# Causal linear attention, layer norms and routed mixture-of-experts feed-forward block

A Trainium2 kernel in raw Bass, and a series of changes to it. Each change is traced through the code, then its result is given.

The kernel runs 16 token tiles of 128 rows, four per batch, through causal linear attention, a residual add and a layer norm, then a top-k expert router, the shared and routed expert products and a second layer norm. Each engine has its own hand-written queue, and matching `slot` functions on TensorE, ScalarE, VectorE and GpSimd software-pipeline one tile per slot, with later tiles' projections and earlier batches' routing mixed in. The eight PSUM banks have fixed roles during the attention slots and are reused in the expert phase; in the slots `tbk` (bank 3) holds the transposed attention output in columns 0 to 127 and the output projection plus residual in columns 128 to 255. Order between engines, and between most dependent instructions on one engine, comes from counting semaphores, most of whose thresholds are computed from tile, batch and chunk indices. The expert phase streams weight chunks through four slots of `raw`, splits them into high and low parts, and accumulates into banks 0 to 3 before the final norm writes `yo`, which shares the bytes of `xtok`.

## The inputs

The reference program's inputs, by name, type and shape:

~~~text
L0_attn_x: float32 [4, 512, 128]
L0_attn_W_qkv: float32 [384, 128]
L0_attn_W_out: float32 [128, 128]
L0_ffn_gate_w: float32 [64, 128]
L0_ffn_gate_bias: float32 [64]
L0_ffn_Wg: float32 [64, 88, 128]
L0_ffn_Wu: float32 [64, 88, 128]
L0_ffn_Wd: float32 [64, 128, 88]
L0_ffn_Sg: float32 [176, 128]
L0_ffn_Su: float32 [176, 128]
L0_ffn_Sd: float32 [128, 176]
~~~

## The kernel

This version passes the check below.

~~~python
from contextlib import ExitStack
import concourse.bass as bass
from concourse import mybir
TOK, E = 2048, 128
BATCH, SEQ = 4, 512
HEADS, HD = 16, 8
P = 128
NT = TOK // P
TPB = SEQ // P
NE, INTER = 64, 88
SHARED = 2 * INTER
GROUPS, TOPK, TOPG = 8, 8, 4
GE = NE // GROUPS
RSCALE = 2.5
SC = -(-SHARED // P)
RPC = P // NE
RC = INTER // RPC
NCH = SC + RC
SLOTS = 4
ROUNDS = RC // SLOTS
QB = TOK // 512
HA = HD + 1
HP = HA * HD
THIRDS = ((0, 6), (6, 5), (11, 5))
CW = 3 * P
NONE = -3.0e38
C_CAUSAL = 0
C_BMASK = C_CAUSAL + P
C_IDENT = C_BMASK + HEADS * HA
C_END = C_IDENT + P
def build(nc, x_tok, x_t, w_qkv, w_out, gate_w, gate_bias, w_chunks, consts, out):
    f32 = mybir.dt.float32
    f32r = mybir.dt.float32r
    ALU = mybir.AluOpType
    ACT = mybir.ActivationFunctionType
    AX = mybir.AxisListType
    ds = bass.ds
    ctx = ExitStack()
    with ctx:
        def sb(name, shape, dt=f32):
            return ctx.enter_context(nc.sbuf_tensor(name, shape, dt))
        def sem(name):
            return ctx.enter_context(nc.semaphore(name))
        xtok = sb("xtok", [P, NT, E])
        xt = sb("xt", [P, 4, P])
        wqkv = sb("wqkv", [P, 3 * E])
        wo = sb("wo", [P, E])
        gw = sb("gw", [P, NE])
        bias = sb("bias", [P, NE])
        cst = sb("cst", [P, C_END])
        causal = cst[:, C_CAUSAL:C_CAUSAL + P]
        bmask = cst[:, C_BMASK:C_BMASK + HEADS * HA]
        ident = cst[:, C_IDENT:C_IDENT + P]
        ex = sb("ex", [P, 4, 2 * E])
        re = sb("re", [P, 4, 2 * E])
        fea = sb("fea", [P, 4, 2 * E])
        vaug = sb("vaug", [P, 4, HEADS, HA])
        pr = sb("pr", [P, 2, HEADS, HA, HD])
        qs = sb("qs", [P, 2, HEADS, HA, HD])
        hs = sb("hs", [P, 2, HEADS * HA, HD // 2])
        qt = sb("qt", [P, 2, P])
        num = sb("num", [P, 2, HEADS, HA])
        nsum = sb("nsum", [P, 2, HEADS, HA])
        sm = sb("sm", [P, 4, HEADS * HA])
        den = sb("den", [P, 2, HEADS])
        rden = sb("rden", [P, 2, HEADS])
        ao = sb("ao", [P, 2, E])
        aot = sb("aot", [P, 2, E])
        xa = sb("xa", [P, TPB, E])
        bns = sb("bns", [P, TPB, 6])
        st = sb("st", [P, TPB, 5])
        mean = sb("mean", [P, TPB])
        vare = sb("vare", [P, TPB])
        std = sb("std", [P, TPB])
        rstd = sb("rstd", [P, TPB])
        shift = sb("shift", [P, TPB])
        x1s = sb("x1s", [P, TPB, E])
        x1ts = sb("x1ts", [P, TPB * P])
        identr = sb("identr", [P, P], f32r)
        x1th = sb("x1th", [P, TOK], f32r)
        x1tl = sb("x1tl", [P, TOK], f32r)
        sc = sb("sc", [P, TPB, NE])
        sfc = sb("sfc", [P, TPB * GROUPS, GE])
        ta = sb("ta", [P, TPB * GROUPS, 4])
        tb = sb("tb", [P, TPB * GROUPS, 4])
        tc = sb("tc", [P, TPB * GROUPS, 2])
        td = sb("td", [P, TPB * GROUPS, 2])
        te = sb("te", [P, TPB * GROUPS, 2])
        tf = sb("tf", [P, TPB * GROUPS, 1])
        gs = sb("gs", [P, TPB, GROUPS])
        gtop = sb("gtop", [P, TPB, GROUPS])
        gtake = sb("gtake", [P, TPB, GROUPS])
        gleft = sb("gleft", [P, TPB, GROUPS])
        gm = sb("gm", [P, TPB * GROUPS])
        sg4 = sb("sg4", [P, TPB * GROUPS, GE])
        top = sb("top", [P, TPB, TOPK])
        left = sb("left", [P, TPB, NE])
        wt = sb("wt", [P, TPB, NE])
        wsum = sb("wsum", [P, 3, TPB])
        rwd = sb("rwd", [P, NT, NE, RPC])
        rt = sb("rt", [P, TOK])
        raw = sb("raw", [P, SLOTS, CW])
        wh = sb("wh", [P, SLOTS, CW], f32r)
        wl = sb("wl", [P, SLOTS, CW], f32r)
        ug = sb("ug", [P, 4, 512])
        hh = sb("hh", [P, 4, 512])
        hhi = sb("hhi", [P, 4, 512], f32r)
        hlo = sb("hlo", [P, 4, 512], f32r)
        osb = sb("osb", [P, QB, 512])
        bns2 = sb("bns2", [P, NT, 6])
        mv2 = sb("mv2", [P, NT, 2])
        vare2 = sb("vare2", [P, NT])
        std2 = sb("std2", [P, NT])
        rstd2 = sb("rstd2", [P, NT])
        shift2 = sb("shift2", [P, NT])
        yo = xtok
        bank = [ctx.enter_context(nc.psum_tensor(f"bank{i}", [P, 512], f32)) for i in range(8)]
        pj, sbk, ob, tbk = bank[0], bank[1], bank[2], bank[3]
        cum = bank[4:7]
        qtb = pj[:, 3 * E:3 * E + P]
        bbk = bank[7]
        tails = [bank[4], bank[5], bank[7], bank[6]]
        ou = bank[0:4]
        gbk = [bank[4], bank[7]]
        ubk = [bank[5], bank[6]]
        s_wqkv = sem("s_wqkv")
        s_cst = sem("s_cst")
        s_small = sem("s_small")
        s_xtok = sem("s_xtok")
        s_xt = [sem(f"s_xt{i}") for i in range(4)]
        s_ones = sem("s_ones")
        s_proj = sem("s_proj")
        s_ex = sem("s_ex")
        s_re = sem("s_re")
        s_fea = sem("s_fea")
        s_vev = sem("s_vev")
        s_pr = sem("s_pr")
        s_cum = sem("s_cum")
        s_qs = sem("s_qs")
        s_hs = sem("s_hs")
        s_num = sem("s_num")
        s_nsum = sem("s_nsum")
        s_qt = sem("s_qt")
        s_qte = sem("s_qte")
        s_o = sem("s_o")
        s_st = sem("s_st")
        s_sm = sem("s_sm")
        s_den = sem("s_den")
        s_rden = sem("s_rden")
        s_ao = sem("s_ao")
        s_aot = sem("s_aot")
        s_aote = sem("s_aote")
        s_y = sem("s_y")
        s_xa = sem("s_xa")
        s_bn = sem("s_bn")
        s_mv = sem("s_mv")
        s_vare = sem("s_vare")
        s_std = sem("s_std")
        s_rstd = sem("s_rstd")
        s_shift = sem("s_shift")
        s_x1 = sem("s_x1")
        s_x1t = sem("s_x1t")
        s_x1te = sem("s_x1te")
        s_x1h = sem("s_x1h")
        s_x1l = sem("s_x1l")
        s_lg = sem("s_lg")
        s_sig = sem("s_sig")
        s_sfc = sem("s_sfc")
        s_grp = sem("s_grp")
        s_rch = sem("s_rch")
        s_settled = sem("s_settled")
        s_rw = sem("s_rw")
        s_rtt = sem("s_rtt")
        s_idr = sem("s_idr")
        s_rte = sem("s_rte")
        s_raw = [sem(f"s_raw{i}") for i in range(SLOTS)]
        s_wh = sem("s_wh")
        s_wl = sem("s_wl")
        s_g = sem("s_g")
        s_u = sem("s_u")
        s_silu = sem("s_silu")
        s_ur = sem("s_ur")
        s_h = sem("s_h")
        s_hhi = sem("s_hhi")
        s_hlo = sem("s_hlo")
        s_d = sem("s_d")
        s_osb = [sem(f"s_osb{n}") for n in range(QB)]
        s_ot = sem("s_ot")
        s_bn2 = sem("s_bn2")
        s_mv2 = sem("s_mv2")
        s_va2 = sem("s_va2")
        s_sd2 = sem("s_sd2")
        s_rs2 = sem("s_rs2")
        s_sh2 = sem("s_sh2")
        s_yo = sem("s_yo")
        s_out = sem("s_out")
        FIRST, SECOND, INNER, LAST = range(4)
        STEPS = 13
        block = ctx.enter_context(nc.Block())
        @block.sync
        def _(sp):
            def load_x(t, b, c):
                sp.dma_start(xt[:, c, :], x_t[:, ds(t * P, P)]).then_inc(s_xt[c], 16)
            for c in range(3):
                load_x(c, 0, c)
            sp.dma_start(cst[:, :], consts).then_inc(s_cst, 16)
            load_x(3, 0, 3)
            sp.dma_start(wo[:, :], w_out).then_inc(s_small, 16)
            sp.dma_start(gw[:, :], gate_w).then_inc(s_small, 16)
            sp.dma_start(bias[:, :], gate_bias).then_inc(s_small, 16)
            sp.dma_start(xtok[:, :, :], x_tok).then_inc(s_xtok, 16)
            for ci in range(SLOTS):
                sp.dma_start(raw[:, ci, :], w_chunks[ci]).then_inc(s_raw[ci], 16)
            with sp.Fori(1, BATCH) as b:
                for c in range(4):
                    sp.wait_ge(s_proj, 4 * b + c - 3)
                    load_x(4 * b + c, b, c)
            def load_chunk(ci, k):
                sp.wait_ge(s_wh, ci - SLOTS + 1)
                sp.wait_ge(s_wl, ci - SLOTS + 1)
                sp.dma_start(raw[:, k, :], w_chunks[ds(ci, 1)].rearrange("a p n -> p (a n)"))\
                  .then_inc(s_raw[k], 16)
            with sp.Fori(1, NCH // SLOTS) as i:
                for k in range(SLOTS):
                    load_chunk(SLOTS * i + k, k)
            for k in range(NCH % SLOTS):
                load_chunk(NCH - NCH % SLOTS + k, k)
            for n in range(QB):
                sp.wait_ge(s_yo, 4 * (n + 1))
                sp.dma_start(out[:, 4 * n:4 * n + 4, :], yo[:, 4 * n:4 * n + 4, :]).then_inc(s_out, 16)
            sp.wait_ge(s_out, 16 * QB)
        @block.gpsimd
        def _(pool):
            for c in range(4):
                pool.memset(vaug[:, c, :, HD:HA], 1.0).then_inc(s_ones, 1)
            pool.sem_inc(s_x1l, 1)
            def outer(t, c, k):
                pool.wait_ge(s_fea, t + 1)
                pool.wait_ge(s_vev, t + 1)
                nc.gpsimd.tensor_tensor(
                    pr[:, k], fea[:, c, E:2 * E].rearrange("p (h d) -> p h d", h=HEADS).unsqueeze(2)
                    .to_broadcast([P, HEADS, HA, HD]),
                    vaug[:, c].unsqueeze(3).to_broadcast([P, HEADS, HA, HD]), ALU.mult).then_inc(s_pr, 1)
            def pairs(t, k):
                pool.wait_ge(s_qs, 3 * t + 3)
                v = qs[:, k].rearrange("p h a d -> p (h a) d")
                nc.gpsimd.tensor_tensor(hs[:, k], v[:, :, 0:HD // 2], v[:, :, HD // 2:HD], ALU.add)\
                    .then_inc(s_hs, 1)
            def finish(b):
                pool.wait_ge(s_x1te, b + 1)
                pool.wait_ge(s_x1h, b + 1)
                nc.gpsimd.tensor_tensor(x1tl[:, ds(512 * b, 512)], x1ts[:, :],
                                        x1th[:, ds(512 * b, 512)].bitcast(f32), ALU.subtract)\
                    .then_inc(s_x1l, 1)
            def biased(b):
                pool.wait_ge(s_sig, b + 1)
                nc.gpsimd.tensor_tensor(sfc[:, :, :].rearrange("p (t g) e -> p t (g e)", t=TPB), sc[:, :, :],
                                        bias[:, :].unsqueeze(1).to_broadcast([P, TPB, NE]), ALU.add)\
                    .then_inc(s_sfc, 1)
            def slot(b, c, kind):
                t = 4 * b + c
                if not (kind == LAST and c >= 2):
                    outer(t + 2, (c + 2) % 4, c % 2)
                if c == 3 and kind != FIRST:
                    biased(b - 1)
                if not (kind == LAST and c == 3):
                    pairs(t + 1, (c + 1) % 2)
                if c == 2 and kind != FIRST:
                    finish(b - 1)
            outer(0, 0, 0)
            outer(1, 1, 1)
            pairs(0, 0)
            pool.wait_ge(s_small, 48)
            for c in range(4):
                slot(0, c, FIRST)
            slot(1, 0, SECOND)
            with pool.Fori(1, BATCH - 1) as b:
                for c in (1, 2, 3):
                    slot(b, c, INNER)
                slot(b + 1, 0, INNER)
            for c in (1, 2, 3):
                slot(BATCH - 1, c, LAST)
            def split_weights(ci, k):
                pool.wait_ge(s_wh, ci + 1)
                nc.gpsimd.tensor_tensor(wl[:, k, :], raw[:, k, :], wh[:, k, :].bitcast(f32),
                                        ALU.subtract).then_inc(s_wl, 1)
            def chunk(ci, j, last=False):
                for n in range(QB):
                    if n == 1 and not last:
                        split_weights(ci + 1, (j + 1) % SLOTS)
                    pool.wait_ge(s_hhi, 4 * ci + n + 1)
                    nc.gpsimd.tensor_tensor(hlo[:, n, :], hh[:, n, :], hhi[:, n, :].bitcast(f32),
                                            ALU.subtract).then_inc(s_hlo, 1)
            split_weights(0, 0)
            finish(BATCH - 1)
            biased(BATCH - 1)
            for ci in range(SC):
                chunk(ci, ci)
            with pool.Fori(0, ROUNDS - 1) as i:
                for j in range(SC, SC + SLOTS):
                    chunk(SLOTS * i + j, j)
            for ci in range(NCH - SLOTS, NCH):
                chunk(ci, ci, ci == NCH - 1)
        @block.scalar
        def _(act):
            act.dma_start(wqkv[:, :], w_qkv).then_inc(s_wqkv, 16)
            act.wait_ge(s_ones, 4)
            def exps(t, c, queried=None):
                act.wait_ge(s_proj, t + 1)
                if queried is not None:
                    act.wait_ge(s_qt, queried)
                nc.scalar.activation(ex[:, c, :], pj[:, 0:2 * E], ACT.Exp).then_inc(s_ex, 1)
                nc.scalar.activation(re[:, c, :], pj[:, 0:2 * E], ACT.Relu).then_inc(s_re, 1)
                nc.scalar.activation(vaug[:, c, :, 0:HD],
                                     pj[:, 2 * E:3 * E].rearrange("p (h d) -> p h d", h=HEADS), ACT.Copy)\
                    .then_inc(s_vev, 1)
            def query(t, k):
                act.wait_ge(s_qt, t + 1)
                nc.scalar.activation(qt[:, k, :], qtb, ACT.Copy).then_inc(s_qte, 1)
            def out_transpose(t, k):
                act.wait_ge(s_aot, t + 1)
                nc.scalar.activation(aot[:, k, :], tbk[:, 0:P], ACT.Copy).then_inc(s_aote, 1)
            def residual(t, c):
                act.wait_ge(s_y, t + 1)
                nc.scalar.activation(xa[:, c, :], tbk[:, P:2 * P], ACT.Copy).then_inc(s_xa, 1)
            def deviation(b):
                act.wait_ge(s_vare, b + 1)
                nc.scalar.activation(std[:, :], vare[:, :], ACT.Sqrt).then_inc(s_std, 1)
            def normalise(b):
                act.wait_ge(s_shift, b + 1)
                for c in range(4):
                    nc.scalar.activation(x1s[:, c, :], xa[:, c, :], ACT.Identity, bias=shift[:, c:c + 1],
                                         scale=rstd[:, c:c + 1]).then_inc(s_x1, 1)
            def x1_transpose(b, src):
                act.wait_ge(s_x1t, b + 1)
                act.wait_ge(s_x1l, b + 1)
                nc.scalar.activation(x1ts[:, :], src[:, :], ACT.Copy).then_inc(s_x1te, 1)
                nc.scalar.activation(x1th[:, ds(512 * b, 512)], src[:, :], ACT.Copy).then_inc(s_x1h, 1)
            def scores(b, src):
                act.wait_ge(s_lg, b + 1)
                nc.scalar.activation(sc[:, :, :], src[:, 0:4 * NE].rearrange("p (c e) -> p c e", c=4), ACT.Sigmoid)\
                    .then_inc(s_sig, 1)
            def weights(b, src):
                act.wait_ge(s_rtt, b + 1)
                nc.scalar.activation(rt[:, ds(512 * b, 512)], src[:, :], ACT.Copy).then_inc(s_rte, 1)
            def slot(b, c, kind):
                t = 4 * b + c
                if not (kind == LAST):
                    exps(t + 3, (c + 3) % 4, t + 2)
                if not (kind == LAST and c == 3):
                    query(t + 1, (c + 1) % 2)
                if not (kind == FIRST and c == 0):
                    out_transpose(t - 1, (c + 1) % 2)
                if c == 1 and kind != FIRST:
                    normalise(b - 1)
                if c == 2 and kind != FIRST:
                    x1_transpose(b - 1, bbk)
                if c == 3 and kind != FIRST:
                    scores(b - 1, bbk)
                if c == 1 and kind != FIRST:
                    act.wait_ge(s_x1, 4 * b)
                if not (kind == FIRST and c == 0):
                    residual(t - 1, (c + 3) % 4)
                if c == 0 and kind != FIRST:
                    deviation(b - 1)
            exps(0, 0)
            exps(1, 1)
            exps(2, 2)
            query(0, 0)
            act.wait_ge(s_cst, 16)
            nc.scalar.activation(identr[:, :], ident, ACT.Copy).then_inc(s_idr, 1)
            for c in range(4):
                slot(0, c, FIRST)
            slot(1, 0, SECOND)
            with act.Fori(1, BATCH - 1) as b:
                for c in (1, 2, 3):
                    slot(b, c, INNER)
                slot(b + 1, 0, INNER)
            for c in (1, 2, 3):
                slot(BATCH - 1, c, LAST)
            act.wait_ge(s_raw[0], 16)
            nc.scalar.activation(wh[:, 0, :], raw[:, 0, :], ACT.Copy).then_inc(s_wh, 1)
            weights(0, bbk)
            out_transpose(NT - 1, 1)
            residual(NT - 1, 3)
            weights(1, bbk)
            deviation(BATCH - 1)
            normalise(BATCH - 1)
            def split_weights(ci, k, loaded):
                act.wait_ge(s_raw[k], loaded)
                nc.scalar.activation(wh[:, k, :], raw[:, k, :], ACT.Copy).then_inc(s_wh, 1)
            def upper(u, n):
                act.wait_ge(s_h, u + 1)
                nc.scalar.activation(hhi[:, n, :], hh[:, n, :], ACT.Copy).then_inc(s_hhi, 1)
            def chunk(ci, j, i, first=False, last=False, shared=False):
                for n in range(QB):
                    u = 4 * ci + n
                    act.wait_ge(s_g, u + 1)
                    silu = ug[:, n, :] if shared else gbk[n % 2][:, :]
                    nc.scalar.activation(silu, gbk[n % 2][:, :], ACT.Silu).then_inc(s_silu, 1)
                    if n == 0 and not last:
                        split_weights(ci + 1, (j + 1) % SLOTS, 16 * (i + (j + 1) // SLOTS + 1))
                    if not (first and n == 0):
                        upper(u - 1, (n + 3) % 4)
            x1_transpose(BATCH - 1, tbk)
            act.wait_ge(s_rch, STEPS * (BATCH - 2) + 9)
            scores(BATCH - 1, tbk)
            for ci in range(SC):
                chunk(ci, ci, 0, first=ci == 0, shared=True)
            weights(BATCH - 2, ubk[0])
            weights(BATCH - 1, ubk[1])
            with act.Fori(0, ROUNDS - 1) as i:
                for j in range(SC, SC + SLOTS):
                    chunk(SLOTS * i + j, j, i)
            for j in range(SC, SC + SLOTS):
                chunk(SLOTS * (ROUNDS - 1) + j, j, ROUNDS - 1, last=j == SC + SLOTS - 1)
            upper(4 * NCH - 1, 3)
            def sums_out(n):
                act.wait_ge(s_d, 4 * NCH - 3 + n)
                nc.scalar.activation(osb[:, n, :], ou[n][:, :], ACT.Copy).then_inc(s_osb[n], 1)
            sums_out(0)
            for n in range(QB):
                if n + 1 < QB:
                    sums_out(n + 1)
                act.wait_ge(s_va2, n + 1)
                nc.scalar.activation(std2[:, 4 * n:4 * n + 4], vare2[:, 4 * n:4 * n + 4], ACT.Sqrt)\
                    .then_inc(s_sd2, 1)
                act.wait_ge(s_sh2, n + 1)
                for t in range(4 * n, 4 * n + 4):
                    c = t % 4
                    nc.scalar.activation(yo[:, t, :], tails[n][:, P * c:P * c + P], ACT.Identity,
                                         bias=shift2[:, t:t + 1], scale=rstd2[:, t:t + 1]).then_inc(s_yo, 1)
        @block.vector
        def _(dve):
            V = nc.vector
            def elu(t, c):
                dve.wait_ge(s_re, t + 1)
                V.scalar_tensor_tensor(fea[:, c, :], ex[:, c, :], 1.0, re[:, c, :], ALU.min, ALU.add)\
                    .then_inc(s_fea, 1)
            def times_q(t, c, k, j):
                h0, m = THIRDS[j]
                dve.wait_ge(s_cum, 3 * t + j + 1)
                V.tensor_tensor(qs[:, k, h0:h0 + m],
                                cum[j][:, 0:HP * m].rearrange("p (h a d) -> p h a d", h=m, a=HA),
                                fea[:, c, HD * h0:HD * (h0 + m)].rearrange("p (h d) -> p h d", h=m)
                                .unsqueeze(2).to_broadcast([P, m, HA, HD]), ALU.mult).then_inc(s_qs, 1)
            def state(b, c):
                dve.wait_ge(s_st, 3 * b + c + 1)
                V.tensor_tensor(sm[:, c, :], sbk[:, 0:HEADS * HA], bmask, ALU.mult).then_inc(s_sm, 1)
            def total(t, k):
                dve.wait_ge(s_hs, t + 1)
                V.tensor_reduce(num[:, k].rearrange("p h a -> p (h a)"), hs[:, k], AX.X, ALU.add)\
                    .then_inc(s_num, 1)
            def with_state(t, b, c, k):
                dve.wait_ge(s_num, t + 1)
                if c:
                    dve.wait_ge(s_o, 3 * b + c)
                    V.tensor_tensor(nsum[:, k], ob[:, 0:HEADS * HA].rearrange("p (h a) -> p h a", h=HEADS),
                                    num[:, k], ALU.add).then_inc(s_nsum, 1)
            def denominator(b, c, k):
                if c:
                    dve.wait_ge(s_nsum, 3 * b + c)
                o = nsum[:, k] if c else num[:, k]
                V.tensor_scalar(den[:, k, :].unsqueeze(2), o[:, :, HD:HA], 1e-6, None, ALU.max).then_inc(s_den, 1)
            def reciprocal(t, k):
                dve.wait_ge(s_den, t + 1)
                V.reciprocal(rden[:, k, :], den[:, k, :]).then_inc(s_rden, 1)
            def divide(t, c, k):
                dve.wait_ge(s_rden, t + 1)
                o = nsum[:, k] if c else num[:, k]
                V.tensor_tensor(ao[:, k, :].rearrange("p (h d) -> p h d", h=HEADS), o[:, :, 0:HD],
                                rden[:, k, :].unsqueeze(2).to_broadcast([P, HEADS, HD]), ALU.mult)\
                    .then_inc(s_ao, 1)
            def statistics(t, c):
                dve.wait_ge(s_xa, t + 1)
                V.bn_stats(bns[:, c, :], xa[:, c, :]).then_inc(s_bn, 1)
            def variance(b):
                half = E // 2
                dve.wait_ge(s_bn, 4 * b + 4)
                V.tensor_tensor(st[:, :, 0:1], bns[:, :, 1:2], bns[:, :, 4:5], ALU.add).then_inc(s_mv, 1)
                V.tensor_tensor(st[:, :, 1:2], bns[:, :, 1:2], bns[:, :, 4:5], ALU.subtract).then_inc(s_mv, 1)
                V.tensor_tensor(st[:, :, 2:3], bns[:, :, 2:3], bns[:, :, 5:6], ALU.add).then_inc(s_mv, 1)
                dve.wait_ge(s_mv, 6 * b + 3)
                V.tensor_scalar(mean[:, :].unsqueeze(2), st[:, :, 0:1], 0.5, None, ALU.mult).then_inc(s_mv, 1)
                V.tensor_tensor(st[:, :, 3:4], st[:, :, 1:2], st[:, :, 1:2], ALU.mult).then_inc(s_mv, 1)
                V.tensor_scalar(st[:, :, 4:5], st[:, :, 2:3], 0.5 / half, 1e-5, ALU.mult, ALU.add).then_inc(s_mv, 1)
                dve.wait_ge(s_mv, 6 * b + 6)
                V.scalar_tensor_tensor(vare[:, :].unsqueeze(2), st[:, :, 3:4], 0.25, st[:, :, 4:5],
                                       ALU.mult, ALU.add).then_inc(s_vare, 1)
            def scale(b):
                dve.wait_ge(s_std, b + 1)
                V.reciprocal(rstd[:, :], std[:, :]).then_inc(s_rstd, 1)
            def shifts(b):
                dve.wait_ge(s_rstd, b + 1)
                V.scalar_tensor_tensor(shift[:, :], mean[:, :], -1.0, rstd[:, :], ALU.mult, ALU.mult)\
                    .then_inc(s_shift, 1)
            def add(ins):
                ins.then_inc(s_rch, 1)
            def settled(signal, value):
                dve.wait_ge(signal, value)
                dve.sem_inc(s_settled, 1)
            GSTEPS = 11
            def pairwise(out_, a, b_, op):
                V.tensor_tensor(out_, a, b_, op).then_inc(s_grp, 1)
            def group_1(b):
                dve.wait_ge(s_sfc, b + 1)
                pairwise(ta[:, :, :], sfc[:, :, 0:4], sfc[:, :, 4:8], ALU.max)
                pairwise(tb[:, :, :], sfc[:, :, 0:4], sfc[:, :, 4:8], ALU.min)
            def group_2(b):
                dve.wait_ge(s_grp, GSTEPS * b + 2)
                pairwise(tc[:, :, :], ta[:, :, 0:2], ta[:, :, 2:4], ALU.max)
                pairwise(td[:, :, :], ta[:, :, 0:2], ta[:, :, 2:4], ALU.min)
                pairwise(te[:, :, :], tb[:, :, 0:2], tb[:, :, 2:4], ALU.max)
            def group_3(b):
                dve.wait_ge(s_grp, GSTEPS * b + 5)
                pairwise(te[:, :, :], te[:, :, :], td[:, :, :], ALU.max)
                pairwise(ta[:, :, 0:1], tc[:, :, 0:1], tc[:, :, 1:2], ALU.max)
                pairwise(tb[:, :, 0:1], tc[:, :, 0:1], tc[:, :, 1:2], ALU.min)
            def group_4(b):
                dve.wait_ge(s_grp, GSTEPS * b + 8)
                pairwise(tf[:, :, :], te[:, :, 0:1], te[:, :, 1:2], ALU.max)
            def group_5(b):
                dve.wait_ge(s_grp, GSTEPS * b + 9)
                pairwise(tb[:, :, 0:1], tb[:, :, 0:1], tf[:, :, :], ALU.max)
            def group_6(b):
                dve.wait_ge(s_grp, GSTEPS * b + 10)
                pairwise(gs[:, :, :].rearrange("p t g -> p (t g)").unsqueeze(2), ta[:, :, 0:1], tb[:, :, 0:1], ALU.add)
            def route_1(b):
                settled(s_grp, GSTEPS * b + GSTEPS)
                for c in range(TPB):
                    last = V.max(gtop[:, c, :], gs[:, c, :])
                add(last)
            def route_2(b):
                dve.wait_ge(s_rch, STEPS * b + 1)
                add(V.tensor_copy(gtake[:, :, 0:TOPG], gtop[:, :, 0:TOPG]))
            def route_3(b):
                settled(s_rch, STEPS * b + 2)
                for c in range(TPB):
                    last = V.match_replace(gleft[:, c, :], gtake[:, c, :], gs[:, c, :], NONE)
                add(last)
            def route_4(b):
                dve.wait_ge(s_rch, STEPS * b + 3)
                add(V.tensor_scalar(gm[:, :], gleft[:, :, :].rearrange("p t g -> p (t g)"), NONE, None, ALU.is_equal))
            def route_5(b):
                dve.wait_ge(s_rch, STEPS * b + 4)
                add(V.tensor_tensor(sg4[:, :, :], sfc[:, :, :],
                                    gm[:, :].unsqueeze(2).to_broadcast([P, TPB * GROUPS, GE]), ALU.mult))
            def route_6(b):
                dve.wait_ge(s_rch, STEPS * b + 5)
                add(V.tensor_scalar(sg4[:, :, :], sg4[:, :, :], 0.0, None, ALU.add))
            sview = sg4[:, :, :].rearrange("p (t g) e -> p t (g e)", t=TPB)
            def route_7(b):
                settled(s_rch, STEPS * b + 6)
                for c in range(TPB):
                    last = V.max(top[:, c, :], sview[:, c, :])
                add(last)
            def route_8(b):
                settled(s_rch, STEPS * b + 7)
                for c in range(TPB):
                    last = V.match_replace(left[:, c, :], top[:, c, :], sview[:, c, :], NONE)
                add(last)
            def route_9(b):
                dve.wait_ge(s_rch, STEPS * b + 8)
                add(V.scalar_tensor_tensor(wt[:, :, :], left[:, :, :], NONE, sc[:, :, :], ALU.is_equal, ALU.mult))
            def route_10(b):
                dve.wait_ge(s_rch, STEPS * b + 9)
                add(V.tensor_reduce(wsum[:, 0, :], wt[:, :, :], AX.X, ALU.add))
            def route_11(b):
                dve.wait_ge(s_rch, STEPS * b + 10)
                add(V.tensor_scalar(wsum[:, 1, :], wsum[:, 0, :], 1e-20, None, ALU.add))
            def route_12(b):
                dve.wait_ge(s_rch, STEPS * b + 11)
                add(V.reciprocal(wsum[:, 2, :], wsum[:, 1, :]))
            def route_13(b):
                dve.wait_ge(s_rch, STEPS * b + 12)
                add(V.scalar_tensor_tensor(wt[:, :, :], wt[:, :, :], RSCALE,
                                           wsum[:, 2, :].unsqueeze(2).to_broadcast([P, TPB, NE]),
                                           ALU.mult, ALU.mult))
            def route_14(b):
                dve.wait_ge(s_rch, STEPS * b + 13)
                V.tensor_copy(rwd[:, ds(TPB * b, TPB), :, :], wt[:, :, :].unsqueeze(3).to_broadcast([P, TPB, NE, RPC]))\
                    .then_inc(s_rw, 1)
            def slot(b, c, kind):
                t = 4 * b + c
                k, c1, k1 = c % 2, (c + 1) % 4, (c + 1) % 2
                norm = kind != FIRST
                groups = c == 3 and norm
                experts = c == 0 and kind == INNER
                running = not (kind == LAST and c == 3)
                if not (kind == LAST and c >= 2):
                    elu(t + 2, (c + 2) % 4)
                total(t, k)
                if c < 3:
                    state(b, c)
                if c == 1 and norm:
                    scale(b - 1)
                if experts:
                    route_3(b - 2)
                with_state(t, b, c, k)
                if c == 1 and norm:
                    shifts(b - 1)
                if experts:
                    route_4(b - 2)
                if running:
                    times_q(t + 1, c1, k1, 0)
                if experts:
                    route_5(b - 2)
                denominator(b, c, k)
                if running:
                    times_q(t + 1, c1, k1, 1)
                if experts:
                    route_6(b - 2)
                reciprocal(t, k)
                if running:
                    times_q(t + 1, c1, k1, 2)
                if experts:
                    route_7(b - 2)
                divide(t, c, k)
                if experts:
                    route_8(b - 2)
                if groups:
                    group_1(b - 1)
                    group_2(b - 1)
                if experts:
                    route_9(b - 2)
                if not (kind == FIRST and c == 0):
                    statistics(t - 1, (c + 3) % 4)
                if groups:
                    group_3(b - 1)
                    group_4(b - 1)
                    group_5(b - 1)
                if c == 0 and norm:
                    variance(b - 1)
                if experts:
                    route_10(b - 2)
                    route_11(b - 2)
                    route_12(b - 2)
                    route_13(b - 2)
                    route_14(b - 2)
                if groups:
                    group_6(b - 1)
                    route_1(b - 1)
                    route_2(b - 1)
            V.memset(gtake[:, :, TOPG:GROUPS], -NONE)
            elu(0, 0)
            elu(1, 1)
            for j in range(3):
                times_q(0, 0, 0, j)
            dve.wait_ge(s_cst, 16)
            for c in range(4):
                slot(0, c, FIRST)
            slot(1, 0, SECOND)
            with dve.Fori(1, BATCH - 1) as b:
                for c in (1, 2, 3):
                    slot(b, c, INNER)
                slot(b + 1, 0, INNER)
            for c in (1, 2, 3):
                slot(BATCH - 1, c, LAST)
            before, last = BATCH - 2, BATCH - 1
            route_3(before)
            statistics(NT - 1, 3)
            route_4(before)
            variance(last)
            route_5(before)
            route_6(before)
            route_7(before)
            scale(last)
            route_8(before)
            shifts(last)
            route_9(before)
            route_10(before)
            route_11(before)
            route_12(before)
            route_13(before)
            route_14(before)
            def shared_unit(u):
                n = u % 4
                dve.wait_ge(s_silu, u + 1)
                dve.wait_ge(s_u, u + 1)
                V.tensor_tensor(hh[:, n, :], ubk[n % 2][:, :], ug[:, n, :], ALU.mult).then_inc(s_h, 1)
            shared_unit(0)
            group_1(last)
            group_2(last)
            shared_unit(1)
            group_3(last)
            group_4(last)
            group_5(last)
            group_6(last)
            shared_unit(2)
            route_1(last)
            route_2(last)
            route_3(last)
            route_4(last)
            shared_unit(3)
            route_5(last)
            route_6(last)
            route_7(last)
            shared_unit(4)
            route_8(last)
            route_9(last)
            route_10(last)
            shared_unit(5)
            route_11(last)
            route_12(last)
            route_13(last)
            route_14(last)
            for u in range(6, 4 * SC):
                shared_unit(u)
            def chunk(ci):
                for n in range(QB):
                    u = 4 * ci + n
                    dve.wait_ge(s_u, u + 1)
                    V.tensor_tensor(ug[:, n, :], ubk[n % 2][:, :], rt[:, 512 * n:512 * n + 512], ALU.mult)\
                        .then_inc(s_ur, 1)
                    dve.wait_ge(s_ur, u + 1 - 4 * SC)
                    dve.wait_ge(s_silu, u + 1)
                    V.tensor_tensor(hh[:, n, :], gbk[n % 2][:, :], ug[:, n, :], ALU.mult).then_inc(s_h, 1)
            dve.wait_ge(s_rte, BATCH)
            with dve.Fori(0, ROUNDS) as i:
                for j in range(SC, SC + SLOTS):
                    chunk(SLOTS * i + j)
            for n in range(QB):
                q = slice(4 * n, 4 * n + 4)
                dve.wait_ge(s_ot, n + 1)
                for t in range(4 * n, 4 * n + 4):
                    c = t % 4
                    V.bn_stats(bns2[:, t, :], tails[n][:, P * c:P * c + P]).then_inc(s_bn2, 1)
                for t in range(4 * n, 4 * n + 4):
                    dve.wait_ge(s_bn2, t + 1)
                    V.bn_aggr(mv2[:, t, :], bns2[:, t, :]).then_inc(s_mv2, 1)
                dve.wait_ge(s_mv2, 4 * n + 4)
                V.tensor_scalar(vare2[:, q].unsqueeze(2), mv2[:, q, 1:2], 1e-5, None, ALU.add).then_inc(s_va2, 1)
                dve.wait_ge(s_sd2, n + 1)
                V.reciprocal(rstd2[:, q], std2[:, q]).then_inc(s_rs2, 1)
                dve.wait_ge(s_rs2, n + 1)
                V.scalar_tensor_tensor(shift2[:, q].unsqueeze(2), mv2[:, q, 0:1], -1.0, rstd2[:, q].unsqueeze(2),
                                       ALU.mult, ALU.mult).then_inc(s_sh2, 1)
        @block.tensor
        def _(pe):
            mm = nc.tensor.matmul
            def project(t, c, nth, first, t_query=None):
                pe.wait_ge(s_xt[c], 16 * nth)
                if not first:
                    pe.wait_ge(s_vev, t)
                if t_query is not None:
                    pe.wait_ge(s_qte, t_query)
                mm(pj[:, 0:3 * E], xt[:, c, :], wqkv[:, :], start=True, stop=True).then_inc(s_proj, 1)
            def query(t, c):
                pe.wait_ge(s_fea, t + 1)
                nc.tensor.transpose(qtb, fea[:, c, 0:E], ident).then_inc(s_qt, 1)
            def running(t, k, j, first=False):
                h0, m = THIRDS[j]
                if j == 0:
                    pe.wait_ge(s_pr, t + 1)
                if not first:
                    pe.wait_ge(s_qs, 3 * t + j - 2)
                mm(cum[j][:, 0:HP * m], causal, pr[:, k, h0:h0 + m].rearrange("p h a d -> p (h a d)"),
                   start=True, stop=True).then_inc(s_cum, 1)
            def sums(b, c, first):
                t = 4 * b + c
                if c:
                    pe.wait_ge(s_qte, t + 1)
                    pe.wait_ge(s_sm, 3 * b + c)
                    if not (first and c == 1):
                        pe.wait_ge(s_nsum, 3 * b + c - 1)
                    mm(ob[:, 0:HEADS * HA], qt[:, c % 2, :], sm[:, c - 1, :], start=True, stop=True)\
                        .then_inc(s_o, 1)
                if c < 3:
                    if c == 0 and not first:
                        pe.wait_ge(s_sm, 3 * b)
                    elif c == 0:
                        pe.wait_ge(s_vev, t + 1)
                        pe.wait_ge(s_fea, t + 1)
                    mm(sbk[:, 0:HEADS * HA], fea[:, c, E:2 * E],
                       vaug[:, c].rearrange("p h a -> p (h a)"), start=(c == 0), stop=True,
                       skip_group_check=True).then_inc(s_st, 1)
            def out_transpose(t, k, first=False):
                pe.wait_ge(s_ao, t + 1)
                if not first:
                    pe.wait_ge(s_xa, t)
                nc.tensor.transpose(tbk[:, 0:P], ao[:, k, :], ident).then_inc(s_aot, 1)
            def output(t, k):
                pe.wait_ge(s_aote, t + 1)
                mm(tbk[:, P:2 * P], ident, xtok[:, ds(t, 1), :].rearrange("p a e -> p (a e)"), start=True, stop=False)
                mm(tbk[:, P:2 * P], aot[:, k, :], wo[:, :], start=False, stop=True).then_inc(s_y, 1)
            def x1_transpose(b, dst):
                pe.wait_ge(s_x1, 4 * b + 4)
                for c in range(4):
                    last = nc.tensor.transpose(dst[:, P * c:P * c + P], x1s[:, c, :], ident)
                last.then_inc(s_x1t, 1)
            def logits(b, dst):
                pe.wait_ge(s_x1te, b + 1)
                pe.wait_ge(s_x1h, b + 1)
                for c in range(4):
                    last = mm(dst[:, NE * c:NE * c + NE], x1ts[:, P * c:P * c + P], gw[:, :], start=True, stop=True)
                last.then_inc(s_lg, 1)
            def weights(b, dst):
                pe.wait_ge(s_rw, b + 1)
                for c in range(4):
                    last = nc.tensor.transpose(dst[:, P * c:P * c + P],
                                               rwd[:, TPB * b + c].rearrange("p e r -> p (e r)"), ident)
                last.then_inc(s_rtt, 1)
            def slot(b, c, kind):
                t = 4 * b + c
                if kind != LAST:
                    project(t + 3, (c + 3) % 4, b + 1 + (c >= 1), False, t + 1)
                if not (kind == LAST and c == 3):
                    if kind == LAST:
                        pe.wait_ge(s_vev, NT)
                        pe.wait_ge(s_qte, t + 1)
                    query(t + 1, (c + 1) % 4)
                sums(b, c, kind == FIRST)
                if not (kind == LAST and c == 3):
                    running(t + 1, (c + 1) % 2, 0)
                    running(t + 1, (c + 1) % 2, 1)
                if not (kind == FIRST and c == 0):
                    out_transpose(t - 1, (c + 1) % 2, kind == FIRST and c == 1)
                if c == 2 and kind != FIRST:
                    x1_transpose(b - 1, bbk)
                if not (kind == LAST and c == 3):
                    running(t + 1, (c + 1) % 2, 2)
                if not (kind == FIRST and c == 0):
                    output(t - 1, (c + 1) % 2)
                if c == 2 and kind != FIRST:
                    logits(b - 1, bbk)
            pe.wait_ge(s_wqkv, 16)
            project(0, 0, 1, True)
            project(1, 1, 1, False)
            project(2, 2, 1, False)
            pe.wait_ge(s_cst, 16)
            pe.wait_ge(s_vev, 3)
            query(0, 0)
            for j in range(3):
                running(0, 0, j, True)
            pe.wait_ge(s_small, 48)
            pe.wait_ge(s_xtok, 16)
            for c in range(4):
                slot(0, c, FIRST)
            slot(1, 0, SECOND)
            with pe.Fori(1, BATCH - 1) as b:
                for c in (1, 2, 3):
                    slot(b, c, INNER)
                slot(b + 1, 0, INNER)
            for c in (1, 2, 3):
                slot(BATCH - 1, c, LAST)
            def product(dst, k, col, hi, lo, start, stop):
                mm(dst, wh[:, k, col:col + P], hi, start=start, stop=False, skip_group_check=True)
                mm(dst, wh[:, k, col:col + P], lo, start=False, stop=False, skip_group_check=True)
                return mm(dst, wl[:, k, col:col + P], hi, start=False, stop=stop, skip_group_check=True)
            def down(u, k, n):
                pe.wait_ge(s_hlo, u + 1)
                product(ou[n][:, :], k, 2 * P, hhi[:, n, :], hlo[:, n, :], False, True).then_inc(s_d, 1)
            LAG = 3
            def gate_up(u, k, n):
                xs = slice(512 * n, 512 * n + 512)
                product(gbk[n % 2][:, :], k, 0, x1th[:, xs], x1tl[:, xs], True, True).then_inc(s_g, 1)
                product(ubk[n % 2][:, :], k, P, x1th[:, xs], x1tl[:, xs], True, True).then_inc(s_u, 1)
            def residual(n):
                xs = slice(512 * n, 512 * n + 512)
                if n == 0:
                    pe.wait_ge(s_idr, 1)
                    pe.wait_ge(s_vev, NT)
                elif n == 1:
                    pe.wait_ge(s_sm, 3 * BATCH)
                elif n == 2:
                    pe.wait_ge(s_nsum, 3 * BATCH)
                else:
                    pe.wait_ge(s_sig, BATCH)
                mm(ou[n][:, :], identr[:, :], x1th[:, xs], start=True, stop=False, skip_group_check=True)
                mm(ou[n][:, :], identr[:, :], x1tl[:, xs], start=False, stop=False, skip_group_check=True)
            def chunk(ci, j, n0=0):
                pe.wait_ge(s_wh, ci + 1)
                pe.wait_ge(s_wl, ci + 1)
                for n in range(n0, QB):
                    u = 4 * ci + n
                    if j == 0 and n == 3:
                        residual(3)
                    pe.wait_ge(s_h, u - 1)
                    gate_up(u, j % SLOTS, n)
                    if 4 * j + n >= LAG:
                        down(u - LAG, (4 * j + n - LAG) // 4 % SLOTS, (n - LAG) % 4)
            pe.wait_ge(s_qs, 3 * NT)
            pe.wait_ge(s_qte, NT)
            pe.wait_ge(s_wl, 1)
            gate_up(0, 0, 0)
            pe.wait_ge(s_sig, BATCH - 1)
            weights(0, bbk)
            out_transpose(NT - 1, 1)
            residual(0)
            output(NT - 1, 1)
            residual(1)
            residual(2)
            pe.wait_ge(s_rte, 1)
            weights(1, bbk)
            pe.wait_ge(s_rte, 2)
            gate_up(1, 0, 1)
            x1_transpose(BATCH - 1, tbk)
            logits(BATCH - 1, tbk)
            pe.wait_ge(s_x1l, BATCH + 1)
            chunk(0, 0, 2)
            chunk(1, 1)
            pe.wait_ge(s_h, 4 * SC)
            weights(BATCH - 2, ubk[0])
            weights(BATCH - 1, ubk[1])
            pe.wait_ge(s_rte, BATCH)
            with pe.Fori(0, ROUNDS) as i:
                for j in range(SC, SC + SLOTS):
                    chunk(SLOTS * i + j, j)
            def tail(n, hidden):
                pe.wait_ge(s_osb[n], 1)
                pe.wait_ge(s_h, hidden)
                for c in range(4):
                    last = nc.tensor.transpose(tails[n][:, P * c:P * c + P], osb[:, n, P * c:P * c + P], ident)
                last.then_inc(s_ot, 1)
            down(4 * NCH - 3, 1, 1)
            tail(0, 4 * NCH - 1)
            down(4 * NCH - 2, 1, 2)
            tail(1, 4 * NCH - 1)
            down(4 * NCH - 1, 1, 3)
            tail(2, 4 * NCH)
            tail(3, 4 * NCH)
def layouts(L0_attn_x, L0_attn_W_qkv, L0_attn_W_out, L0_ffn_gate_w, L0_ffn_gate_bias, L0_ffn_Wg, L0_ffn_Wu,
            L0_ffn_Wd, L0_ffn_Sg, L0_ffn_Su, L0_ffn_Sd):
    import numpy as np
    x = np.asarray(L0_attn_x).reshape(TOK, E)
    chunks = np.zeros((NCH, P, CW), np.float32)
    def rows_to_columns(w, first, count, at):
        full = np.zeros((count * P, E), np.float32)
        full[:w.shape[0]] = w
        chunks[first:first + count, :, at:at + P] = full.reshape(count, P, E).transpose(0, 2, 1)
    rows_to_columns(np.asarray(L0_ffn_Sg), 0, SC, 0)
    rows_to_columns(np.asarray(L0_ffn_Su), 0, SC, P)
    for w, at in ((L0_ffn_Wg, 0), (L0_ffn_Wu, P)):
        by_chunk = np.asarray(w).reshape(NE, RC, RPC, E).transpose(1, 3, 0, 2)
        chunks[SC:, :, at:at + P] = by_chunk.reshape(RC, E, P)
    sd = np.zeros((SC * P, E), np.float32)
    sd[:SHARED] = np.asarray(L0_ffn_Sd).T
    chunks[0:SC, :, 2 * P:3 * P] = sd.reshape(SC, P, E)
    by_chunk = np.asarray(L0_ffn_Wd).reshape(NE, E, RC, RPC).transpose(2, 0, 3, 1)
    chunks[SC:, :, 2 * P:3 * P] = by_chunk.reshape(RC, P, E)
    cst = np.zeros((P, C_END), np.float32)
    p = np.arange(P)
    scale = float(HD) ** -0.5
    cst[:, C_CAUSAL:C_CAUSAL + P] = (p[:, None] <= p[None, :]) * scale
    cst[:, C_BMASK:C_BMASK + HEADS * HA] = (p[:, None] // HD == np.arange(HEADS * HA)[None, :] // HA) * scale
    cst[:, C_IDENT:C_IDENT + P] = p[:, None] == p[None, :]
    return {
        "x_tok": np.ascontiguousarray(x.reshape(NT, P, E).transpose(1, 0, 2)),
        "x_t": np.ascontiguousarray(x.T),
        "w_qkv": np.ascontiguousarray(np.asarray(L0_attn_W_qkv).T),
        "w_out": np.ascontiguousarray(np.asarray(L0_attn_W_out).T),
        "gate_w": np.ascontiguousarray(np.asarray(L0_ffn_gate_w).T),
        "gate_bias": np.ascontiguousarray(np.broadcast_to(np.asarray(L0_ffn_gate_bias)[None, :], (P, NE))),
        "w_chunks": chunks,
        "consts": cst,
    }
def kernel(**inputs):
    import concourse.bacc as _bacc
    from concourse.bass_utils import run_bass_kernel_spmd as _run
    nc = _bacc.Bacc("TRN2", target_bir_lowering=False, num_devices=1)
    arrays, args = {}, []
    for name, a in layouts(**inputs).items():
        arrays[f"in_{name}"] = a
        args.append(nc.dram_tensor(f"in_{name}", a.shape, mybir.dt.from_np(a.dtype), kind="ExternalInput").ap())
    o = nc.dram_tensor("out_x", (BATCH, SEQ, E), mybir.dt.float32, kind="ExternalOutput").ap()
    build(nc, *args, o.rearrange("b (j p) e -> p (b j) e", p=P))
    r = _run(nc, [arrays], core_ids=[0])
    return r.results[0]["out_x"]
~~~

## The check

Each version is built for the chip and then run in the instruction-level simulator with its race detector on. The run must end, and the outputs must be finite and agree with the reference within bounds. A version can fail by a data race (a PSUM bank conflict among them), a semaphore race, a deadlock, NaN or inf, wrong values, a read of memory that it has not written, or a refusal by the build. The simulator fills memory that was never written with NaN and refuses most reads of bytes that still belong to an earlier tile.

## Change 1, to the kernel above

~~~diff
--- before.py
+++ after.py
@@ -833,7 +833,6 @@
             for j in range(3):
                 running(0, 0, j, True)
             pe.wait_ge(s_small, 48)
-            pe.wait_ge(s_xtok, 16)
             for c in range(4):
                 slot(0, c, FIRST)
             slot(1, 0, SECOND)
~~~

The change removes the TensorE wait `pe.wait_ge(s_xtok, 16)` that stood ahead of the first `slot` call, so no engine waits on `s_xtok` any more. Two things are to be checked: whether the `x_tok` DMA has landed in `xtok` before `output` first reads it, and whether ScalarE's writes of `yo`, which shares the bytes of `xtok`, are ordered after that DMA.

`output` first reads `xtok` for tile 0, in `slot(0, 1, FIRST)`. That slot opens with `project` for tile 4, whose `pe.wait_ge(s_xt[c], 16 * nth)` is `s_xt[0]` at 32. The second 16 comes from `load_x` of tile 4, which SP issues in the first trip of `sp.Fori(1, BATCH)`, behind the `x_tok` DMA on the same queue. The Trainium skill's DMA page says that a 128-partition copy uses all 16 engines, that each consumes its ring in order, and that each engine's increment lands only after every earlier write from that engine. A count of 32 therefore means that all 16 engines have landed their share of `xtok`.

ScalarE writes `yo` only in its closing loop. Long before, `exps` for tile 4 waits for `s_proj` at 5, posted by the matmul that TensorE issues after the `s_xt[0]` wait, so the DMA has landed by then. The last reader of `xtok`, `output(NT - 1, 1)`, posts `s_y` 16, and `residual(NT - 1, 3)` waits for it. Both orders hold without `s_xtok`.

Verdict: it passes the check.

Result: the version passed the check.

## Change 2, to the kernel above

~~~diff
--- before.py
+++ after.py
@@ -778,11 +778,12 @@
                 pe.wait_ge(s_ao, t + 1)
                 if not first:
                     pe.wait_ge(s_xa, t)
+                mm(tbk[:, P:2 * P], ident, xtok[:, ds(t, 1), :].rearrange("p a e -> p (a e)"),
+                   start=True, stop=False, skip_group_check=True)
                 nc.tensor.transpose(tbk[:, 0:P], ao[:, k, :], ident).then_inc(s_aot, 1)
             def output(t, k):
                 pe.wait_ge(s_aote, t + 1)
-                mm(tbk[:, P:2 * P], ident, xtok[:, ds(t, 1), :].rearrange("p a e -> p (a e)"), start=True, stop=False)
-                mm(tbk[:, P:2 * P], aot[:, k, :], wo[:, :], start=False, stop=True).then_inc(s_y, 1)
+                mm(tbk[:, P:2 * P], aot[:, k, :], wo[:, :], start=False, stop=True, skip_group_check=True).then_inc(s_y, 1)
             def x1_transpose(b, dst):
                 pe.wait_ge(s_x1, 4 * b + 4)
                 for c in range(4):
~~~

The change moves the `xtok` matmul from `output` to `out_transpose`, ahead of the transpose into `tbk[:, 0:P]`, and sets `skip_group_check=True` on both residual matmuls. Two things are to be checked: whether the moved write follows ScalarE's read of the previous tile's `tbk[:, P:2 * P]`, and whether the `aot` matmul still accumulates onto the `xtok` product after that transpose.

ScalarE's `residual` for tile t - 1 reads `tbk[:, P:2 * P]` and brings `s_xa` to t. The moved matmul of tile t stands behind `pe.wait_ge(s_xa, t)`. ScalarE's read of `tbk[:, 0:P]` for tile t - 1 was awaited through `s_aote` in the preceding `output`. Tile 0 has no predecessor in this bank. The first place holds.

The bank now receives, in order, the `xtok` matmul with `start=True` into columns 128 to 255, the transpose into columns 0 to 127, and the `aot` matmul with `start=False` into columns 128 to 255. The transpose is a matmul group of its own and carries the first flag. The Trainium skill's PSUM page says that this flag clears the written bits of the whole 2 KiB bank in the quadrants written, whichever columns are named, and leaves the data.

All 128 partitions are written, so the bits over the `xtok` product are cleared. The `aot` matmul finds them clear and overwrites where it should add. `residual` copies attention output alone into `xa`; the input is lost from every tile, and the norm, routing and output follow from wrong values.

Verdict: it gives wrong values.

Result: the version gave wrong values.

~~~text
output 0 (4, 512, 128): relative error 1.329e+00 (under 2e-2 is asked for); farthest at (1, 502, 71): -3.602015972137451 for 2.6457529067993164
~~~

## Change 3, on top of change 1

~~~diff
--- before.py
+++ after.py
@@ -357,8 +357,6 @@
                     x1_transpose(b - 1, bbk)
                 if c == 3 and kind != FIRST:
                     scores(b - 1, bbk)
-                if c == 1 and kind != FIRST:
-                    act.wait_ge(s_x1, 4 * b)
                 if not (kind == FIRST and c == 0):
                     residual(t - 1, (c + 3) % 4)
                 if c == 0 and kind != FIRST:
@@ -780,8 +778,8 @@
                     pe.wait_ge(s_xa, t)
                 nc.tensor.transpose(tbk[:, 0:P], ao[:, k, :], ident).then_inc(s_aot, 1)
             def output(t, k):
+                mm(tbk[:, P:2 * P], ident, xtok[:, ds(t, 1), :].rearrange("p a e -> p (a e)"), start=True, stop=False)
                 pe.wait_ge(s_aote, t + 1)
-                mm(tbk[:, P:2 * P], ident, xtok[:, ds(t, 1), :].rearrange("p a e -> p (a e)"), start=True, stop=False)
                 mm(tbk[:, P:2 * P], aot[:, k, :], wo[:, :], start=False, stop=True).then_inc(s_y, 1)
             def x1_transpose(b, dst):
                 pe.wait_ge(s_x1, 4 * b + 4)
~~~

The change deletes ScalarE's wait on `s_x1` before `residual` and, in `output`, issues the `xtok` matmul before the wait on `s_aote`. Two things are to be checked: whether `normalise` has finished reading `xa` when `residual` overwrites its first tile, and whether the matmul into `tbk[:, P:2 * P]` stays clear of ScalarE's read of `tbk[:, 0:P]` in the same bank.

In ScalarE's `slot` at c == 1, `normalise(b - 1)` reads `xa[:, 0, :]` in its first activation, and `residual` then writes `xa[:, 0, :]`. The `s_y` it waits for descends from `s_aote`, posted by `out_transpose` ahead of `normalise`. With the `s_x1` wait deleted, no completion count orders the write after the read. This is a fault, but `normalise` first runs in the slot of tile 5.

In TensorE's `slot(0, 1, FIRST)`, `out_transpose` for tile 0 transposes into `tbk[:, 0:P]` and posts `s_aot` 1. `running` then writes `cum[2]`, another bank, and `output` issues the `xtok` matmul into `tbk[:, P:2 * P]` at once. ScalarE's `out_transpose` waits for `s_aot` at 1 only and reads `tbk[:, 0:P]`. Its `s_aote` increment is awaited after the matmul, so the two are unordered.

Both cover 128 partitions of bank 3. The Trainium skill's PSUM page makes a TensorE write beside a ScalarE read in one bank and quadrant a collision even at disjoint columns. Tile 0 meets this before the `xa` fault can arise.

Verdict: it fails with a data race.

Result: the version failed with a data race.

~~~text
PsumBankConflict: PSUM bank conflict (core 0): Activation READ(bank3) and the earlier PE WRITE(bank3) both use PSUM bank 3, partitions 0-31, and nothing orders them: the earlier instruction is PE instruction #22 and engine Activation is only synchronized with PE instructions through #20. Two engines may not access one 2048-byte PSUM bank within the same 32-partition quadrant at the same time, reads included and whether or not their bytes overlap (here partitions 0-127 on PE and 0-127 on Activation): the bank is one single-ported RAM per partition and the hardware does not arbitrate. On trn2 the NEFF runs to completion and NRT reports TRAINIUM_NC_ERROR_TYPE_PSUM_COLLISION (NRT_EXEC_COMPLETED_WITH_ERR, code 1004), a colliding read can return corrupted data and a colliding Activation or DVE write is mostly dropped; measured for every pairing of a PE write, an Activation read or write and a DVE read or write in one block, clean across quadrants and across banks. Order the two with a semaphore wait, or put them on different banks. (neuron-cc's scheduler fences such pairs, in a pass concourse does not run; Tile serializes the accesses to each PSUM bank.)
[cut]
~~~

## Change 4, to the kernel above

~~~diff
--- before.py
+++ after.py
@@ -778,6 +778,8 @@
                 pe.wait_ge(s_ao, t + 1)
                 if not first:
                     pe.wait_ge(s_xa, t)
+                mm(tbk[:, P:2 * P], ident, xtok[:, ds(t, 1), :].rearrange("p a e -> p (a e)"),
+                   start=True, stop=False, skip_group_check=True)
                 nc.tensor.transpose(tbk[:, 0:P], ao[:, k, :], ident).then_inc(s_aot, 1)
             def output(t, k):
                 pe.wait_ge(s_aote, t + 1)
~~~

The change adds to `out_transpose` a matmul of `ident` and `xtok` into `tbk[:, P:2 * P]` before the transpose, and leaves both matmuls of `output` as they are. Two things are to be checked: whether the `start=True` matmul in `output` replaces the added product so that `xtok` counts once, and whether the added write follows ScalarE's last read of `tbk` for the previous tile.

In `output`, the matmul of `ident` and `xtok` into `tbk[:, P:2 * P]` carries `start=True`. By the Trainium skill's PSUM page that flag clears the bank's written bits and overwrites the addressed elements, so the added product in the same 128 columns is replaced. The `aot` matmul with `start=False` follows directly, with no other write to bank 3 between, and adds once. `residual` reads after `s_y`, which that last matmul posts, so `xtok` counts once.

For tile t - 1 ScalarE reads `tbk` twice: `out_transpose` brings `s_aote` to t and `residual` brings `s_xa` to t. TensorE waited for the first in the preceding `output`, and `pe.wait_ge(s_xa, t)` stands directly ahead of the added matmul. Only tile 0 skips it, with no earlier use of the bank. On the other side, ScalarE's next read waits for `s_aot`, posted by the transpose behind the added matmul; matmuls complete in program order, so the added write has ended. `pe.wait_ge(s_xtok, 16)` precedes every slot, so its operand has landed too.

Verdict: it passes the check.

Result: the version passed the check.
